# A change to a kernel

A Trainium2 kernel in raw Bass. Each change is traced through the code before it is run; then its result is given, and at the end why.

## The inputs

From the reference program:

~~~python
kernel_name = 'mk_flamingo_gated_d1_seqx_r4_378b94'
~~~

The reference program's inputs, by name, type and shape:

~~~text
x: float32 [16, 256, 256]
ctx_1024: float32 [16, 256, 256]
g_xattn: float32 [1]
g_ffn: float32 [1]
L0_xattn_gamma_media: float32 [256]
L0_xattn_beta_media: float32 [256]
L0_xattn_gamma_lat: float32 [256]
L0_xattn_beta_lat: float32 [256]
L0_xattn_Wq: float32 [256, 1024]
L0_xattn_bq: float32 [1024]
L0_xattn_Wkv: float32 [256, 2048]
L0_xattn_bkv: float32 [2048]
L0_xattn_Wo: float32 [1024, 256]
L0_xattn_bo: float32 [256]
L0_ffn_Wg: float32 [256, 8]
L0_ffn_bg: float32 [8]
L0_ffn_W1: float32 [8, 256, 1024]
L0_ffn_b1: float32 [8, 1024]
L0_ffn_W2: float32 [8, 1024, 256]
L0_ffn_b2: float32 [8, 256]
~~~

## The kernel

This version passes the check below. Parts that the changes do not touch are left out, as marked.

~~~python
from contextlib import ExitStack
import concourse.bass as bass
from concourse import mybir
F32 = mybir.dt.float32
F32R = mybir.dt.float32r
I32 = mybir.dt.int32
U32 = mybir.dt.uint32
ALU = mybir.AluOpType
ACT = mybir.ActivationFunctionType
AX_X = mybir.AxisListType.X
P = 128
B, T, D = 16, 256, 256
H, DH = 8, 128
INNER = H * DH
KEYS = 2 * T
# ... lines 16 to 21 stand in the diff
JT = KEYS // P
STEPS = B * H
TOKENS = B * T
TOK_TILES = TOKENS // P
PAIRS = TOKENS * TOP
ROWS = (PAIRS + E * (P - 1)) // P
# ... lines 28 to 35 left out
EARLY = sum(HOME_TILES)
EARLY_B = 14
assert EARLY_B * T * TOP // E > HOME_TILES[0] * TILE
assert -(-EARLY_B * T * (TOP - 1) // (E - 1)) >= HOME_TILES[1] * TILE
HOME_SUB = [n * SUB for n in HOME_TILES]
EARLY_SUB = EARLY * SUB
LATE_SUB = ROWS - EARLY_SUB
LATE_WIDE = SUB * (WIDE - EARLY)
# ... lines 44 to 49 stand in the diff
FT = F // P
PB = 2
PARTS = FT // PB
# ... lines 53 to 59 left out
def blocks_of(t):
    return PB if t < WIDE else 2 * PB
# ... lines 62 to 65 left out
N_RAW, N_PH, N_HS, N_HT, N_XT, N_XG, N_YO = 2, 3, 2, 3, 2, 2, 2
N_W1S = PARTS
LAG = 2
# ... lines 69 to 75 stand in the diff
G_STEP = 4
E_STEP = 5
# ... lines 78 to 82 left out
W2_STEPS = {STEPS - 1: (0, 1), STEPS: (2, 3)}
NAMES_STEP = 14
# ... lines 85 to 91 stand in the diff
        if i + 1 < STEPS:
            units += [("k", i + 1), ("q", i + 1)]
        m, w = (i - 1) // JT + 1, (i - 1) % JT
# ... lines 95 to 108 left out
    after = [(kind, B - 1) for kind in "tgr"]
# ... lines 110 to 112 left out
        self.eng, self.sem, self.n = eng, sem, 0
    def mark(self, instruction):
        self.n += 1
        instruction.then_inc(self.sem, 1)
    def wait(self):
        self.eng.wait_ge(self.sem, self.n)
# ... lines 119 to 123 left out
def build(nc, A):
    before, steps, after = plan_units()
    order = before + [u for s in steps for u in s] + after
    number = {u: n for n, u in enumerate(order)}
    hi_order = [u for u in order if u[0] in "kqvo"]
    hi_number = {u: n for n, u in enumerate(hi_order)}
    read_number = {u: n for group in ("zt", "kqvogr")
                   for n, u in enumerate(u for u in order if u[0] in group)}
    with ExitStack() as top:
        def sem(name):
            return top.enter_context(nc.semaphore(name))
        def alloc(stack, name, shape, dt=F32):
            return stack.enter_context(nc.sbuf_tensor(name, shape, dt))
# ... lines 137 to 139 left out
        ident = alloc(top, "ident", [P, P])
        iota8 = alloc(top, "iota8", [P, E])
        lane = alloc(top, "lane", [P, 1])
        lists = dict(
            ids=alloc(top, "ids", [P, TOK_TILES]),
            place=alloc(top, "place", [P, TOP * TT], I32),
            row=alloc(top, "row", [P, 1], I32),
            rowslot=alloc(top, "rowslot", [P, 1]),
            rowexp=alloc(top, "rowexp", [P, 1]),
            token=alloc(top, "token", [P, ROWS], I32),
            early_names=alloc(top, "early_names", [P, EARLY_SUB]),
            expert=alloc(top, "expert", [P, ROWS], I32),
            slot=alloc(top, "slot", [P, ROWS], I32),
# ... lines 153 to 159 stand in the diff
            order_f=alloc(top, "order_f", [P, E]),
            order_i=alloc(top, "order_i", [P, E], I32),
            is_place=alloc(top, "is_place", [P, E, E]),
            begin=alloc(top, "begin", [P, SEGMENTS]),
        )
        pair = ("hi", "lo")
# ... lines 166 to 197 left out
        dram = dict(
            xhat=nc.dram_tensor("xhat_rows", (TOKENS + P, ROW), F32, kind="Internal").ap(),
            lists=nc.dram_tensor("expert_lists", (LISTS, P), F32, kind="Internal").ap(),
        )
        with ExitStack() as first:
            zt = alloc(first, "zt", [P, KD, KEYS])
            z = alloc(first, "z", [P, JT, D])
            kvt0 = [alloc(first, f"kvt0_{s}", [P, KD, KEYS], F32R) for s in pair]
            wkv = [alloc(first, f"wkv_{s}", [P, KD, 2 * INNER], F32R) for s in pair]
# ... lines 207 to 220 stand in the diff
                qt=[[alloc(first, f"qt{i}_{s}", [P, T], F32R) for s in pair] for i in range(2)],
                ot=[[alloc(first, f"ot{i}_{s}", [P, T], F32R) for s in pair] for i in range(2)],
                wo=[alloc(first, f"wo_{s}", [P, H, D], F32R) for s in pair],
            )
            programs = {}
            layer(nc, programs, A, sem, alloc, space, early, step, work, lists, ident, iota8, lane, dram,
                  before, steps, after, number, hi_number, read_number, LATE_BYTES)
        with nc.Block() as block:
            @block.sync
            def _(sp):
# ... lines 231 to 243 left out
def layer(nc, programs, A, sem, alloc, space, early, step, work, lists, ident, iota8, lane, dram,
# ... lines 245 to 249 left out
    with ExitStack() as ctx:
        late_used = 0
        def sb(name, shape, dt=F32):
            return alloc(ctx, name, shape, dt)
        def late(name, shape, dt=F32):
            nonlocal late_used
            width = 4
            for n in shape[1:]:
                width *= n
# ... lines 259 to 272 stand in the diff
        tgate = late("tgate", [P, 2])
        minus_half = late("minus_half", [P, 4])
        x_raw0 = late("x_raw0", [P, TT, D])
        stats = {"c": late("stats_c", [P, 4, 6])}
        mv_c = late("mv_c", [P, TT, 2])
        ve = {"c": late("ve_c", [P, 4])}
        rs_c = late("rs_c", [P, TT])
# ... lines 280 to 312 left out
        length = late("length", [P, SEGMENTS])
        end = late("end", [P, SEGMENTS])
        zero = late("zero", [P, SEGMENTS])
        offset = late("offset", [P, SEGMENTS])
        jump = late("jump", [P, SEGMENTS - 1])
        place_jump = late("place_jump", [P, SEGMENTS - 1])
        gone = late("gone", [P, SEGMENTS - 1])
        gone_by = late("gone_by", [P, SEGMENTS - 1])
        skipped = late("skipped", [P, 1])
        space(ctx, "unused_late", late_bytes - late_used)
        x2_0 = sb("x2_0", [P, TT, D])
# ... lines 324 to 345 stand in the diff
            ring = [bank(f"ring{i}") for i in range(RING)]
            score = [bank(f"score{i}") for i in range(TT)]
            turn = [bank(f"turn{i}") for i in range(2)]
            proj = bank("proj")
# ... lines 350 to 355 left out
            py = [over[last_o], bank("py1")]
            routing = over[spare]
        order = before + [u for s in steps for u in s] + after
        def bank_of(n):
            return ring[spare] if order[n] in after else ring[n % RING]
# ... lines 361 to 374 stand in the diff
        s_read = sem("unit_read")
        s_aread = sem("unit_read_act")
# ... lines 377 to 379 left out
        s_rsum = sem("rsum")
        s_norm = sem("norm")
# ... lines 382 to 390 stand in the diff
        s_rowst = [sem(f"rows_stored{i}") for i in range(2)]
        s_pad, s_listed, s_row = sem("padding_rows"), sem("listed"), sem("row_ready")
        s_padz, s_chosen, s_place, s_routing = sem("padding_zero"), sem("chosen"), sem("places"), sem("routing_consts")
        s_dve, s_pool = sem("dve_self"), sem("pool_self")
# ... lines 395 to 401 stand in the diff
        s_flat, s_th = sem("flat_read"), sem("hidden_turned")
# ... lines 403 to 407 left out
        s_ph, s_silu, s_hhi, s_hlo = sem("hidden"), sem("hidden_act"), sem("ht_hi"), sem("ht_lo")
# ... lines 409 to 467 left out
        def read_int(eng, tensor, column, top):
            return eng.value_load(tensor[0:1, column:column + 1], min_val=0, max_val=top)
        def expert_of(eng, t):
# ... lines 471 to 508 stand in the diff
                if c >= 3:
                    sp.wait_ge(s_x2, c - 2)
# ... lines 511 to 538 stand in the diff
            sp.dma_start(gate[:, 0:1], A["g_xattn"].partition_broadcast(P)).then_inc(s_small, 16)
            sp.dma_start(gate[:, 1:2], A["g_ffn"].partition_broadcast(P)).then_inc(s_small, 16)
            sp.wait_ge(s_padz, 1)
            sp.dma_start(dram["xhat"][TOKENS:, :], rows[0][:, 0, :]).then_inc(s_pad, 16)
            sp.dma_start(A["out"][TOKENS:, :], rows[0][:, 0, 0:D]).then_inc(s_pad, 16)
            sp.wait_ge(s_routing, N_ROUTING)
            for r in range(0, LISTS, P):
# ... lines 546 to 555 stand in the diff
                             A["L0_ffn_W2"][bass.ds(e, 1), :, :].rearrange("o (g p) d -> p (o g) d", p=P))\
# ... lines 557 to 603 left out
            sp.dma_start(b2[:, :], A["L0_ffn_b2"].rearrange("e d -> (e d)").partition_broadcast(P)).then_inc(s_b2, 16)
# ... lines 605 to 608 left out
        def _(pool):
            own = Later(pool, s_pool)
            pool.memset(ident[:, :], 0.0).then_inc(s_ident0, 1)
            pool.memset(minus_half[:, :], -0.5).then_inc(s_const, 1)
            pool.iota(iota8[:, :], [[1, E]], base=0, channel_multiplier=0,
                      allow_small_or_imprecise_dtypes=True).then_inc(s_const, 1)
            pool.wait_ge(s_ident0, 1)
            pool.affine_select(out=ident[:, :], in_=ident[:, :], compare_op=ALU.not_equal, fill=1.0,
# ... lines 617 to 655 stand in the diff
                if b >= 2:
# ... lines 657 to 662 left out
            def routing_constants():
                def iota(out, base, pattern, per_partition):
                    pool.iota(out, pattern, base=base, channel_multiplier=per_partition,
                              allow_small_or_imprecise_dtypes=True).then_inc(s_routing, 1)
                own.mark(pool.memset(below[:, :], 1.0))
                pool.memset(ones[:, :], 1.0).then_inc(s_routing, 1)
                iota(lane[:, :], 0, [[1, 1]], 1)
                iota(pad_ids[:, :], TOKENS, [[1, P]], 0)
                iota(ids[:, :], 0, [[P, TOK_TILES]], 1)
                own.wait()
                pool.affine_select(out=below[:, :], in_=below[:, :], compare_op=ALU.is_gt, fill=0.0,
                                   base=0, pattern=[[1, P]], channel_multiplier=-1).then_inc(s_routing, 1)
# ... lines 675 to 713 left out
            def scatter(t, s):
# ... lines 715 to 721 left out
                pool.indirect_dma_start(
# ... lines 723 to 741 stand in the diff
                    norm_rows(b - 1)
# ... lines 743 to 773 left out
                    list_tokens(B - 1)
# ... lines 775 to 782 stand in the diff
                act.wait_ge(s_full, n + 1)
                if kind == "k":
                    ins = act.activation(kt[at % 2][0][:, :], src[:, :], ACT.Identity, bias=bk[:, at % H:at % H + 1])
                elif kind == "q":
                    ins = act.activation(qt[at % 2][0][:, :], src[:, 0:T], ACT.Identity, bias=bq[:, at % H:at % H + 1])
                elif kind == "o":
                    ins = act.activation(ot[at % 2][0][:, :], src[:, 0:T], ACT.Identity, bias=bv[:, at % H:at % H + 1])
                else:
                    m, w = at
                    ins = act.activation(v_sb[m % 2][0][:, w, :], src[:, :], ACT.Copy)
                ins.then_inc(s_hi, 1)
# ... lines 794 to 798 left out
            def read_unit(kind, at):
                n = number[kind, at]
                src = bank_of(n)
                act.wait_ge(s_full, n + 1)
                if kind == "z":
                    c, k = at
                    if c:
                        act.wait_ge(s_kvt, c)
                    for s in range(2):
                        last = act.activation(zt[:, k, s * T:(s + 1) * T], src[:, s * T:(s + 1) * T], ACT.Identity,
                                              scale=gamma[:, s, k:k + 1], bias=beta[:, s, k:k + 1])
                else:
                    last = act.activation(x2t[:, :, :], src[:, :].rearrange("p (k t) -> p k t", k=KD), ACT.Copy)
                last.then_inc(s_aread, 1)
# ... lines 813 to 824 left out
            def w1_hi(t, part):
# ... lines 826 to 829 left out
                act.activation(w1s[0][:, part], w1_raw[buffer][:, :, part * PART_W:(part + 1) * PART_W],
                               ACT.Copy).then_inc(s_w1hi, 1)
            def w1_hi_two(t, part):
# ... lines 833 to 835 left out
                act.activation(two_parts(w1s[0], part), raw_parts(t, part), ACT.Copy).then_inc(s_w1hi, 2)
            def silu(n, e):
# ... lines 838 to 843 left out
                    act.wait_ge(s_hlo, n - N_HS + 1)
# ... lines 845 to 851 stand in the diff
                if n >= N_HT:
                    act.wait_ge(s_l2, n - N_HT + 1)
                act.activation(ht[n % N_HT][0][:, :], hs[n % N_HS][:, :], ACT.Copy).then_inc(s_hhi, 1)
# ... lines 855 to 869 stand in the diff
                    for t in range(2):
                        act.wait_ge(s_turn, 2 * (i - 1) + t + 1)
                        act.activation(pt[0][:, 2 * t:2 * t + 2, :],
                                       turn[t][:, :].rearrange("p (j i) -> p j i", j=2), ACT.Copy).then_inc(s_pthi, 1)
# ... lines 874 to 882 left out
                for u in units:
                    if u[0] != "k":
                        hi_part(*u)
                if W1_STEP <= i < W1_STEP + PARTS:
                    w1_hi(0, i - W1_STEP)
# ... lines 888 to 899 stand in the diff
                for q in W2_STEPS.get(i, ()):
# ... lines 901 to 932 left out
        def _(pe):
            def unit(kind, at):
                n = number[kind, at]
                dst = bank_of(n)
                if n >= RING:
# ... lines 938 to 944 stand in the diff
                                       [s[:, k, c0:c0 + width] for s in kvt[b % 2]], k == 0, k == KD - 1)
# ... lines 946 to 951 stand in the diff
                        last = product(pe, dst[:, :], [s[:, k, w * P:(w + 1) * P] for s in kvt[b % 2]],
                                       [s[:, k, c0:c0 + HALF] for s in wkv], k == 0, k == KD - 1)
                elif kind == "o":
                    m, h4 = at // JT, at % JT
                    pe.wait_ge(s_ptlo, 2 * (at + 1))
                    wait_read(pe, ("v", (m, JT - 1)))
# ... lines 958 to 960 left out
                elif kind == "z":
                    c, k = at
                    pe.wait_ge(s_z, c + 1)
# ... lines 964 to 974 left out
                elif kind == "r":
                    pe.wait_ge(s_routing, N_ROUTING)
# ... lines 977 to 980 left out
                else:
                    pe.wait_ge(s_wg, 16)
                    wait_read(pe, ("t", at))
                    for t in range(TT):
                        for k in range(KD):
                            last = pe.matmul(dst[:, t * E:(t + 1) * E], x2t[:, k, t * P:(t + 1) * P],
# ... lines 987 to 993 stand in the diff
                    product(pe, score[t][:, :], [s[:, t * P:(t + 1) * P] for s in qt[n % 2]],
                            [s[:, :] for s in kt[n % 2]], True, True).then_inc(s_score, 1)
# ... lines 996 to 1081 left out
            def turn_names():
                pe.wait_ge(s_names, 16)
                pe.wait_ge(s_diag, 2)
                pe.transpose(routing[:, 0:LATE_SUB], names[0:LATE_SUB, 0:P], ident[0:LATE_SUB, 0:LATE_SUB])\
# ... lines 1086 to 1099 stand in the diff
                    hidden(0)
                if 1 <= i <= STEPS:
# ... lines 1102 to 1104 left out
                if i == STEPS - 1:
                    wait_read(pe, order[number["o", STEPS - 1] - 2])
# ... lines 1107 to 1143 left out
        def _(dve):
            own = Later(dve, s_dve)
            def moments(name, tiles, mv, done, used, turn, at=0):
                dve.wait_ge(used, turn)
                for n, t in enumerate(tiles, at):
                    own.mark(dve.bn_stats(stats[name][:, n, :], t))
                own.wait()
                for n in range(at, at + len(tiles)):
                    last = dve.bn_aggr(mv[:, n, :], stats[name][:, n, :])
                last.then_inc(done, 1)
# ... lines 1154 to 1166 stand in the diff
                if (kind, at) in hi_number:
                    dve.wait_ge(s_hi, hi_number[kind, at] + 1)
                    if kind == "k":
                        hi, lo = kt[at % 2]
                        bias, part = bk[:, at % H:at % H + 1], src[:, :]
                    elif kind == "q":
                        hi, lo = qt[at % 2]
                        bias, part = bq[:, at % H:at % H + 1], src[:, 0:T]
                    elif kind == "o":
                        hi, lo = ot[at % 2]
                        bias, part = bv[:, at % H:at % H + 1], src[:, 0:T]
                    if kind == "v":
                        m, w = at
                        hi, lo = v_sb[m % 2]
                        dve.tensor_tensor(lo[:, w, :], src[:, :], hi[:, w, :].bitcast(F32), ALU.subtract)\
                            .then_inc(s_read, 1)
                    else:
                        dve.scalar_tensor_tensor(out=lo[:, :], in0=part, scalar=bias, in1=hi[:, :].bitcast(F32),
                                                 op0=ALU.add, op1=ALU.subtract).then_inc(s_read, 1)
                    return
                dve.wait_ge(s_full, n + 1)
                if kind == "g":
                    dve.tensor_tensor(gates[:, :, :], src[:, 0:TT * E].rearrange("p (t e) -> p t e", t=TT),
                                      bg[:, :].unsqueeze(1).to_broadcast([P, TT, E]), ALU.add).then_inc(s_read, 1)
                else:
                    dve.tensor_copy(counts[:, :, :, :], src[:, 0:2 * E * TT].rearrange("p (c e t) -> p c e t", c=2, t=TT))\
                        .then_inc(s_read, 1)
# ... lines 1194 to 1385 left out
            def finish(t):
# ... lines 1387 to 1391 left out
                else:
                    e = expert_of(dve, t)
                    if t == EARLY:
                        dve.wait_ge(s_b2, 16)
                    bias = b2[:, bass.ds(e * D, D)]
# ... lines 1397 to 1399 left out
                dve.tensor_tensor(yo[t % N_YO][:, 0:n, :], py[t % 2][:, 0:n * D].rearrange("p (s d) -> p s d", s=n),
                                  bias.unsqueeze(1).to_broadcast([P, n, D]), ALU.add).then_inc(s_pyr, 1)
                dve.wait_ge(s_pyr, t + 1)
                for s in range(n):
                    u = row_of(t) + s
# ... lines 1405 to 1437 stand in the diff
                    maximum(i)
# ... lines 1439 to 1447 left out
                for u in steps[i]:
                    if u[0] in "kq":
                        read_unit(*u)
                if i < STEPS:
                    reciprocal_sum(i)
# ... lines 1453 to 1462 stand in the diff
                        if h == at:
# ... lines 1464 to 1466 left out
                if i == GATHER_STEP - 1:
                    dve.wait_ge(s_early_names, 32)
                    dve.tensor_copy(token[:, 0:EARLY_SUB], early_names[:, :]).then_inc(s_early_token, 1)
# ... lines 1470 to 1540 left out
~~~

## The check

Each version is built for the chip and then run in the instruction-level simulator with its race detector on. The run must end, and the outputs must be finite and agree with the reference within bounds. A version can fail by a data race, a semaphore race, a deadlock, NaN or inf, wrong values, a read of memory that it has not written, or a refusal by the build. The simulator fills memory that was never written with NaN and refuses most reads of bytes that still belong to an earlier tile. The race detector takes semaphore waits and drains, with what follows from them, as order. Queue order serves between TensorE's matmuls and transposes, except in the row-tile case below; on another engine it does not order a compute instruction's write after an earlier compute instruction's read, whatever the distance. It also counts as data races, when nothing orders them, two engines on one PSUM bank and 32-partition quadrant, reads included; two matmuls from different row tiles of one tiling mode into one bank and quadrant; and two Pool instructions in which different Q7 cores both read or both write the same 16 partitions, the cores being counted from each operand's start partition. A wait on an engine's compute instruction covers its earlier compute instructions. Most reads of SBUF or PSUM bytes last written under another tensor's name are refused, padding included.

## Change 1, to the kernel above

~~~diff
--- before.py
+++ after.py
@@ -16,6 +16,7 @@
 E, F, TOP = 8, 1024, 2
 TEMP = 1.0 + 1e-06
 EPS = 1e-5
+VECS = 4 * (D // 128) + 3 * H + 8 * 8
 SCALE = float(DH) ** -0.5
 KD = D // P
 TT = T // P
@@ -44,6 +45,8 @@
 LIST_TILES = TOKENS // P
 LISTS = E * LIST_TILES + LATE_SUB
 HALF = INNER // 2
+FIRST_HEADS = 2
+FIRST_W = FIRST_HEADS * DH
 GAP = E
 ODD = E + 1
 SEGMENTS = 2 * E + 2
@@ -69,7 +72,6 @@
 LEAD = 2
 RING = 3
 A_STEP = 3
-B_STEP = 0
 Z_STEP = 2
 R_STEP = 1
 T_STEP = 3
@@ -85,7 +87,7 @@
 X_TURN = ({step_of(t) + (t < WIDE) for t in range(1, N_TILES - 1) if t + 1 != EARLY} | {step_of(EARLY) - 1})
 X_SPLIT = {step_of(t) + 2 for t in range(WIDE) if t + 1 != EARLY} | {step_of(EARLY) - 1}
 def plan_units():
-    before = [("z", (0, k)) for k in range(KD)] + [("k", 0), ("q", 0)] + [("v", (0, w)) for w in range(JT)]
+    before = [("z", (0, k)) for k in range(KD)] + [("q", 0), ("k", 0)] + [("v", (0, w)) for w in range(JT)]
     steps = []
     for i in range(STEPS + 2):
         units = []
@@ -153,7 +155,7 @@
             wcol=alloc(top, "wcol", [P, ROWS]),
             wjunk=alloc(top, "wjunk", [P, E]),
             warm=alloc(top, "warm", [P, E]),
-            b1t=alloc(top, "b1t", [P, E * FT]),
+            vecs=alloc(top, "vecs", [P, VECS]),
             most=alloc(top, "most", [P, 8]),
             most_at=alloc(top, "most_at", [P, 8], U32),
             home=alloc(top, "home", [P, 2]),
@@ -207,14 +209,16 @@
             wq = [alloc(first, f"wq_{s}", [P, KD, INNER], F32R) for s in pair]
             kvt1 = [alloc(first, f"kvt1_{s}", [P, KD, KEYS], F32R) for s in pair]
             early = dict(zt=zt, z=z, wkv=wkv, wq=wq, kvt=[kvt0, kvt1])
+            step = dict(v_sb=[[alloc(first, f"v0_{s}", [P, JT, HALF], F32R) for s in pair]])
             with ExitStack() as raws:
-                step = dict(
-                    kv_raw=alloc(raws, "kv_raw", [P, KD, 2 * INNER]),
-                    q_raw=alloc(raws, "q_raw", [P, KD, INNER]),
-                    o_raw=alloc(raws, "o_raw", [P, H, D]),
+                step["raw"] = dict(
+                    k0=alloc(raws, "k0_raw", [P, KD, FIRST_W]),
+                    q0=alloc(raws, "q0_raw", [P, KD, FIRST_W]),
+                    v0=alloc(raws, "v0_raw", [P, KD, HALF]),
+                    v1=alloc(raws, "v1_raw", [P, KD, HALF]),
                 )
+            step["v_sb"].append([alloc(first, f"v1_{s}", [P, JT, HALF], F32R) for s in pair])
             step.update(
-                v_sb=[[alloc(first, f"v{i}_{s}", [P, JT, HALF], F32R) for s in pair] for i in range(2)],
                 pt=[alloc(first, f"pt_{s}", [P, JT, T], F32R) for s in pair],
                 probs=[alloc(first, f"probs{i}", [P, TT, KEYS]) for i in range(2)],
                 kt=[[alloc(first, f"kt{i}_{s}", [P, KEYS], F32R) for s in pair] for i in range(2)],
@@ -259,14 +263,9 @@
             late_used += -(-width // 32) * 32
             return sb(name, shape, dt)
         wkv, wq, kvt, zt, z = (early[n] for n in ("wkv", "wq", "kvt", "zt", "z"))
-        kv_raw, q_raw, o_raw, v_sb, pt, probs, kt, qt, ot, wo = (
-            step[n] for n in ("kv_raw", "q_raw", "o_raw", "v_sb", "pt", "probs", "kt", "qt", "ot", "wo"))
+        raw, v_sb, pt, probs, kt, qt, ot, wo = (
+            step[n] for n in ("raw", "v_sb", "pt", "probs", "kt", "qt", "ot", "wo"))
         wg = late("wg", [P, KD, E])
-        bq = late("bq", [P, H])
-        bk = late("bk", [P, H])
-        bv = late("bv", [P, H])
-        gamma = late("gamma", [P, 2, KD])
-        beta = late("beta", [P, 2, KD])
         bo = late("bo", [P, D])
         bg = late("bg", [P, E])
         gate = late("gate", [P, 2])
@@ -324,22 +323,26 @@
         rows0 = sb("rows0", [P, TT, ROW])
         x_raw = [x_raw0] + [sb(f"x_raw{i}", [P, TT, D]) for i in (1, 2)]
         c_raw = [sb(f"c_raw{i}", [P, TT, D]) for i in range(2)]
-        xh = sb("xh", [P, TT, D])
-        stats.update({n: sb("stats_" + n, [P, 4, 6]) for n in "ab"})
+        stats["a"] = sb("stats_a", [P, 4, 6])
         mv_a = sb("mv_a", [P, 4, 2])
-        mv_b = sb("mv_b", [P, TT, 2])
-        ve.update({n: sb("ve_" + n, [P, 4]) for n in "ab"})
+        ve["a"] = sb("ve_a", [P, 4])
         rs_a = sb("rs_a", [P, 4])
-        rs_b = sb("rs_b", [P, TT])
         pad_ids = sb("pad_ids", [P, P])
+        vec_rows = sb("vec_rows", [P, P])
+        raw.update(k1=sb("k1_raw", [P, KD, INNER - FIRST_W]), q1=sb("q1_raw", [P, KD, INNER - FIRST_W]),
+                   o0=sb("o0_raw", [P, H // 2, D]), o1=sb("o1_raw", [P, H // 2, D]))
         x2, rows = [x2_0, x2_1], [rows0, rows1]
-        (ids, place, row, rowslot, rowexp, token, early_names, expert, slot, wcol, wjunk, warm, b1t, most, most_at, home, order_f,
+        (ids, place, row, rowslot, rowexp, token, early_names, expert, slot, wcol, wjunk, warm, vecs, most, most_at, home, order_f,
          order_i, is_place, begin) = (lists[n] for n in (
-             "ids", "place", "row", "rowslot", "rowexp", "token", "early_names", "expert", "slot", "wcol", "wjunk", "warm", "b1t",
+             "ids", "place", "row", "rowslot", "rowexp", "token", "early_names", "expert", "slot", "wcol", "wjunk", "warm", "vecs",
              "most", "most_at", "home", "order_f", "order_i", "is_place", "begin"))
         (w2, hs, names, home_b2, expf, diag, ht, xt, flat, yo, b2, w1_raw, xg, w1s, w2_raw) = (
             work[n] for n in ("w2", "hs", "names", "home_b2", "expf", "diag", "ht", "xt", "flat", "yo", "b2",
                               "w1_raw", "xg", "w1s", "w2_raw"))
+        vec_from = [A["L0_xattn_" + n] for n in ("gamma_media", "gamma_lat", "beta_media", "beta_lat", "bq", "bkv")]
+        gamma, beta = (vecs[:, c:c + 2 * KD].rearrange("p (s k) -> p s k", s=2) for c in (0, 2 * KD))
+        BQ, BK, BV, B1 = (4 * KD + c * H for c in range(4))
+        bq, bk, bv = (vecs[:, c:c + H] for c in (BQ, BK, BV))
         with ExitStack() as banks:
             def bank(name):
                 return banks.enter_context(nc.psum_tensor(name, [P, 512], F32))
@@ -361,14 +364,15 @@
         def turned_bank(t):
             return px[t % 2] if t else routing
         s_ident0, s_ident, s_const = sem("ident0"), sem("ident_ready"), sem("const")
-        s_affine, s_bias, s_small = sem("affine_in"), sem("bias_in"), sem("small_in")
+        s_vec, s_vt, s_vecs, s_small = sem("vectors_in"), sem("vectors_turned"), sem("vectors"), sem("small_in")
         s_win = {name: sem(name + "_in") for name in ("k0", "k1", "q0", "q1", "v0", "v1", "o0", "o1")}
         s_x = [sem(f"x_in{i}") for i in range(3)]
         s_c = [sem(f"c_in{i}") for i in range(2)]
         s_wg = sem("wg_in")
         s_whi = sem("weights_hi")
         s_wlo = {"dve": sem("weights_lo_dve"), "pool": sem("weights_lo_pool")}
-        s_kvt0 = sem("kvt0_hi")
+        s_ve0, s_rs0 = sem("ve0"), sem("rs0")
+        s_z0, s_zt0, s_lat0, s_kvl0 = sem("z0_latents"), sem("z0_turned"), sem("zt0_latents"), sem("kvt0_latents")
         s_tg = sem("tanh_gate")
         s_full = sem("unit_full")
         s_hi = sem("unit_hi")
@@ -382,9 +386,9 @@
         s_turn = sem("turned")
         s_pthi, s_ptlo = sem("pt_hi"), sem("pt_lo")
         s_proj, s_projr = sem("projected"), sem("projection_read")
-        s_mva, s_mvb, s_mvc = sem("mv_a"), sem("mv_b"), sem("mv_c")
-        s_rsa, s_rsb, s_rsc = sem("rs_a"), sem("rs_b"), sem("rs_c")
-        s_cused, s_xh, s_z = sem("media_used"), sem("xh_ready"), sem("z_ready")
+        s_mva, s_mvc = sem("mv_a"), sem("mv_c")
+        s_rsa, s_rsc = sem("rs_a"), sem("rs_c")
+        s_z = sem("z_ready")
         s_kvt, s_xn = sem("kvt_ready"), sem("xn_rows")
         s_x2, s_rows, s_gap, s_egap = sem("x2"), sem("rows"), sem("gap"), sem("egap")
         s_x2st = [sem(f"x2_stored{i}") for i in range(2)]
@@ -395,7 +399,7 @@
         s_early, s_early_names, s_early_token = sem("home_known"), sem("early_names_in"), sem("early_tokens")
         s_w1 = [sem(f"w1_in{i}") for i in range(N_RAW)]
         s_w2 = [sem(f"w2_in{i}") for i in range(E)]
-        s_b1, s_b2, s_home_b2 = sem("b1_in"), sem("b2_in"), sem("home_b2_in")
+        s_b2, s_home_b2 = sem("b2_in"), sem("home_b2_in")
         N_GN = N_XG * SUB
         s_g = [sem(f"gathered{i}") for i in range(N_XG)]
         s_gn = [sem(f"gathered_narrow{i}") for i in range(N_GN)]
@@ -471,38 +475,39 @@
             return read_int(eng, order_i, home_of(t), E - 1) if t < EARLY else read_int(eng, expert, row_of(t), E - 1)
         N_ROUTING = 5
         N_PAD = 2 + -(-LISTS // P)
-        N_AFFINE, N_BIAS, N_SMALL = 4, 3, 4
+        N_VEC, N_SMALL = 7, 4
         def wait_read(eng, unit):
             eng.wait_ge(s_aread if unit[0] in "zt" else s_read, read_number[unit] + 1)
         ov = A["out"][0:TOKENS, :].rearrange("(b t p) d -> b p t d", t=TT, p=P)
         rv = dram["xhat"][0:TOKENS, :].rearrange("(b t p) d -> b p t d", t=TT, p=P)
-        pieces = []
-        for c, name in enumerate("kv"):
-            cols = slice(c * INNER, (c + 1) * INNER)
-            for k in range(KD):
-                pieces.append((name + str(k), A["L0_xattn_Wkv"][k * P:(k + 1) * P, cols], kv_raw[:, k, cols],
-                               [w[:, k, cols] for w in wkv], "dve" if name == "k" else "pool"))
-        for k in range(KD):
-            pieces.insert(KD + k, ("q" + str(k), A["L0_xattn_Wq"][k * P:(k + 1) * P, :], q_raw[:, k, :],
-                                   [w[:, k, :] for w in wq], "dve"))
+        def columns(name, at, width, by):
+            w, of, c0 = {"k": ("L0_xattn_Wkv", wkv, 0), "q": ("L0_xattn_Wq", wq, 0),
+                         "v": ("L0_xattn_Wkv", wkv, INNER)}[name[0]]
+            cols = slice(c0 + at, c0 + at + width)
+            return name, A[w][:, cols].rearrange("(k p) c -> p k c", p=P), raw[name], [s[:, :, cols] for s in of], by
+        rest = INNER - FIRST_W
+        pieces = [columns("k0", 0, FIRST_W, "pool"), columns("q0", 0, FIRST_W, "pool"),
+                  columns("v0", 0, HALF, "dve"), columns("k1", FIRST_W, rest, "pool"),
+                  columns("q1", FIRST_W, rest, "dve"), columns("v1", HALF, HALF, "pool")]
         for c in range(2):
             heads = slice(c * H // 2, (c + 1) * H // 2)
             pieces.append(("o" + str(c), A["L0_xattn_Wo"][c * INNER // 2:(c + 1) * INNER // 2, :]
-                           .rearrange("(h p) n -> p h n", p=P), o_raw[:, heads, :], [w[:, heads, :] for w in wo], "dve"))
-        def hi_weights(act, kinds):
-            for name, _, raw, (hi, _), _ in pieces:
-                if name[0] in kinds:
+                           .rearrange("(h p) n -> p h n", p=P), raw["o" + str(c)], [w[:, heads, :] for w in wo], "dve"))
+        def hi_weights(act, *names):
+            for name, _, r, (hi, _), _ in pieces:
+                if name in names:
                     act.wait_ge(s_win[name], 16)
-                    act.activation(hi, raw, ACT.Copy).then_inc(s_whi, 1)
-        def lo_weights(eng, who, kind):
-            for n, (name, _, raw, (hi, lo), by) in enumerate(pieces):
-                if name[0] == kind and by == who:
+                    act.activation(hi, r[:, :, :], ACT.Copy).then_inc(s_whi, 1)
+        def lo_weights(eng, who, *names):
+            for n, (name, _, r, (hi, lo), by) in enumerate(pieces):
+                if name in names:
+                    assert by == who
                     eng.wait_ge(s_whi, n + 1)
-                    eng.tensor_tensor(lo, raw, hi.bitcast(F32), ALU.subtract).then_inc(s_wlo[who], 1)
-        def weights_split(eng, kind):
+                    eng.tensor_tensor(lo, r[:, :, :], hi.bitcast(F32), ALU.subtract).then_inc(s_wlo[who], 1)
+        def weights_split(eng, name):
             by = [p[4] for p in pieces]
-            last = max(n for n, p in enumerate(pieces) if p[0][0] == kind)
-            eng.wait_ge(s_wlo[by[last]], by[:last + 1].count(by[last]))
+            n = [p[0] for p in pieces].index(name)
+            eng.wait_ge(s_wlo[by[n]], by[:n + 1].count(by[n]))
         @program("sync")
         def _(sp):
             def load(c):
@@ -511,28 +516,17 @@
                 sp.dma_start(x_raw[c % 3][:, :, :],
                              A["x"][c].rearrange("(t p) d -> p t d", p=P)).then_inc(s_x[c % 3], 16)
                 if c >= 2:
-                    sp.wait_ge(s_cused, c - 1)
+                    sp.wait_ge(s_z, c - 1)
                 sp.dma_start(c_raw[c % 2][:, :, :],
                              A["ctx_1024"][c].rearrange("(t p) d -> p t d", p=P)).then_inc(s_c[c % 2], 16)
-            def load_weights(kinds):
-                for name, src, raw, _, _ in pieces:
-                    if name[0] in kinds:
-                        sp.dma_start(raw, src).then_inc(s_win[name], 16)
+            def load_weights(*names):
+                for name, src, r, _, _ in pieces:
+                    if name in names:
+                        sp.dma_start(r[:, :, :], src).then_inc(s_win[name], 16)
             load(0)
-            load_weights("k")
-            with nc.allow_non_contiguous_dma(reason="columns of vectors"):
-                for k, (g, b_) in enumerate((("gamma_media", "beta_media"), ("gamma_lat", "beta_lat"))):
-                    sp.dma_start(gamma[:, k, :], A["L0_xattn_" + g].rearrange("(k p) -> p k", p=P)).then_inc(s_affine, 16)
-                    sp.dma_start(beta[:, k, :], A["L0_xattn_" + b_].rearrange("(k p) -> p k", p=P)).then_inc(s_affine, 16)
-            load_weights("q")
-            with nc.allow_non_contiguous_dma(reason="columns of vectors"):
-                bkv = A["L0_xattn_bkv"]
-                sp.dma_start(bk[:, :], bkv[0:INNER].rearrange("(h p) -> p h", p=P)).then_inc(s_bias, 16)
-                sp.dma_start(bq[:, :], A["L0_xattn_bq"].rearrange("(h p) -> p h", p=P)).then_inc(s_bias, 16)
-                sp.dma_start(bv[:, :], bkv[INNER:].rearrange("(h p) -> p h", p=P)).then_inc(s_bias, 16)
-            load_weights("v")
+            load_weights("k0", "q0", "v0", "k1", "q1", "v1")
             load(1)
-            load_weights("o")
+            load_weights("o0", "o1")
             sp.dma_start(wg[:, :, :], A["L0_ffn_Wg"].rearrange("(k p) e -> p k e", p=P)).then_inc(s_wg, 16)
             sp.dma_start(bo[:, :], A["L0_xattn_bo"].partition_broadcast(P)).then_inc(s_small, 16)
             sp.dma_start(bg[:, :], A["L0_ffn_bg"].partition_broadcast(P)).then_inc(s_small, 16)
@@ -546,10 +540,6 @@
                 n = min(P, LISTS - r)
                 sp.dma_start(dram["lists"][r:r + n, :], pad_ids[0:n, :]).then_inc(s_pad, 16)
             load(2)
-            with nc.allow_non_contiguous_dma(reason="hidden units on the partitions"):
-                for e in range(E):
-                    sp.dma_start(b1t[:, e * FT:(e + 1) * FT], A["L0_ffn_b1"][e].rearrange("(g p) -> p g", p=P))\
-                        .then_inc(s_b1, 16)
             def load_w2(at):
                 e = read_int(sp, order_i, at, E - 1)
                 sp.dma_start(w2_raw[:, at, :, :],
@@ -617,39 +607,31 @@
                                base=0, pattern=[[-1, P]], channel_multiplier=1).then_inc(s_ident, 1)
             pool.wait_ge(s_const, 2)
             pool.memset(rows[0][:, 0, :], 0.0).then_inc(s_padz, 1)
-            def rstd(norm, out, mv, n, ready, count, done):
-                pool.wait_ge(ready, count)
-                own.mark(pool.tensor_scalar(ve[norm][:, 0:n], mv[:, 0:n, 1], EPS, 1.0, ALU.add, ALU.mult))
+            def pow_rstd(norm, out, n, done):
                 own.wait()
                 pool.tensor_tensor(out[:, 0:n], ve[norm][:, 0:n], minus_half[:, 0:n], ALU.pow).then_inc(done, 1)
             def negate(mv):
                 own.mark(pool.tensor_scalar(mv[:, :, 0], mv[:, :, 0], -1.0, 0.0, ALU.mult, ALU.add))
             def norm(out, src, mv, rs, n):
                 return pool.tensor_scalar(out, src, mv[:, n, 0:1], rs[:, n:n + 1], ALU.add, ALU.mult)
-            def prepare_a(c):
-                rstd("a", rs_a, mv_a, 4, s_mva, 2 * (c + 1), s_rsa)
+            def prepare(c):
+                pool.wait_ge(s_mva, 2 * (c + 1))
+                own.mark(pool.tensor_scalar(ve["a"][:, 0:TT], mv_a[:, 0:TT, 1], 1.0 + EPS, EPS * EPS, ALU.mult, ALU.add))
+                own.mark(pool.tensor_scalar(ve["a"][:, TT:2 * TT], mv_a[:, TT:2 * TT, 1], EPS, 1.0, ALU.add, ALU.mult))
+                pow_rstd("a", rs_a, 4, s_rsa)
                 negate(mv_a)
                 own.wait()
-                pool.wait_ge(s_rsa, c + 1)
-                if c:
-                    pool.wait_ge(s_mvb, c)
-                    pool.wait_ge(s_full, number["z", (c - 1, KD - 1)] + 1)
+                pool.wait_ge(s_rsa, c)
+                pool.wait_ge(s_full, number["z", (c - 1, KD - 1)] + 1)
                 for t in range(TT):
-                    last = norm(xh[:, t, :], x_raw[c % 3][:, t, :], mv_a, rs_a, t)
-                last.then_inc(s_xh, 1)
+                    norm(z[:, TT + t, :], x_raw[c % 3][:, t, :], mv_a, rs_a, t)
                 for t in range(TT):
                     last = norm(z[:, t, :], c_raw[c % 2][:, t, :], mv_a, rs_a, TT + t)
-                last.then_inc(s_cused, 1)
-            def prepare_b(c):
-                rstd("b", rs_b, mv_b, TT, s_mvb, c + 1, s_rsb)
-                negate(mv_b)
-                own.wait()
-                pool.wait_ge(s_rsb, c + 1)
-                for t in range(TT):
-                    last = norm(z[:, TT + t, :], xh[:, t, :], mv_b, rs_b, t)
                 last.then_inc(s_z, 1)
             def norm_rows(b):
-                rstd("c", rs_c, mv_c, TT, s_mvc, b + 1, s_rsc)
+                pool.wait_ge(s_mvc, b + 1)
+                own.mark(pool.tensor_scalar(ve["c"][:, 0:TT], mv_c[:, 0:TT, 1], EPS, 1.0, ALU.add, ALU.mult))
+                pow_rstd("c", rs_c, TT, s_rsc)
                 negate(mv_c)
                 own.wait()
                 pool.wait_ge(s_rsc, b + 1)
@@ -723,19 +705,20 @@
                     out=A["out"], out_offset=bass.IndirectOffsetOnAxis(ap=token[:, u:u + 1].bitcast(U32), axis=0),
                     in_=yo[t % N_YO][:, s, :], in_offset=None, compute_op=ALU.add,
                 ).then_inc(s_add, 16)
-            prepare_a(0)
-            prepare_b(0)
-            lo_weights(pool, "pool", "v")
-            routing_constants()
-            prepare_a(1)
+            for c in range(2):
+                cols = slice(TT * c, TT * (c + 1))
+                pool.wait_ge(s_ve0, c + 1)
+                pool.tensor_tensor(rs_a[:, cols], ve["a"][:, cols], minus_half[:, cols], ALU.pow).then_inc(s_rs0, 1)
+            lo_weights(pool, "pool", "k0", "q0", "k1", "v1")
             for i in range(STEPS + 2):
                 b, h = i // H, i % H
                 if i < STEPS:
                     normalise(i)
+                if i == 0:
+                    prepare(1)
+                    routing_constants()
                 if h == A_STEP and b + 2 < B:
-                    prepare_a(b + 2)
-                if h == B_STEP and b + 1 < B:
-                    prepare_b(b + 1)
+                    prepare(b + 2)
                 if h == Z_STEP and b + 1 < B:
                     split_kv(b + 1)
                 if h == R_STEP and 1 <= b < B:
@@ -775,8 +758,12 @@
             pool.wait_ge(s_add, 16 * ROWS)
         @program("scalar")
         def _(act):
-            hi_weights(act, "kqv")
-            act.wait_ge(s_affine, 16 * N_AFFINE)
+            row = 0
+            for source in vec_from:
+                n = source.shape[0] // P
+                act.dma_start(vec_rows[row:row + n, :], source.rearrange("(g p) -> g p", p=P)).then_inc(s_vec, 16)
+                row += n
+            act.dma_start(vec_rows[B1:VECS, :], A["L0_ffn_b1"].rearrange("e (g p) -> (e g) p", p=P)).then_inc(s_vec, 16)
             def hi_part(kind, at):
                 n = number[kind, at]
                 src = bank_of(n)
@@ -845,7 +832,7 @@
                 for g in range(blocks_of(t)):
                     last = act.activation(by_step(hs[n % N_HS], t)[:, g, :],
                                           by_step(ph[n % N_PH] if t < WIDE else turned_of(n), t)[:, g, :], ACT.Silu,
-                                          bias=b1t[:, bass.ds(e * FT + (blocks_of(t) * j + g), 1)])
+                                          bias=vecs[:, bass.ds(e * FT + (B1 + blocks_of(t) * j + g), 1)])
                 last.then_inc(s_silu, 1)
             def hi_h(n):
                 act.wait_ge(s_silu, n + 1)
@@ -855,15 +842,27 @@
             def exp_gap(b):
                 act.wait_ge(s_gap, b + 1)
                 act.activation(egap[:, :], gap[:, :], ACT.Exp).then_inc(s_egap, 1)
-            for n, u in enumerate(before):
-                if n == KD:
-                    act.wait_ge(s_aread, KD)
-                    act.activation(kvt[0][0][:, :, :], zt[:, :, :], ACT.Copy).then_inc(s_kvt0, 1)
-                    hi_weights(act, "o")
-                    act.wait_ge(s_bias, 16 * N_BIAS)
-                hi_part(*u) if u in hi_number else read_unit(*u)
-            act.wait_ge(s_small, 16 * N_SMALL)
-            act.activation(tgate[:, :], gate[:, :], ACT.Tanh).then_inc(s_tg, 1)
+            def first_turned(out, half):
+                cols = slice(half * T, (half + 1) * T)
+                for k in range(KD):
+                    last = act.activation(out[:, k, cols], ring[k][:, cols], ACT.Identity,
+                                          scale=gamma[:, half, k:k + 1], bias=beta[:, half, k:k + 1])
+                return last
+            hi_weights(act, "k0", "q0")
+            act.wait_ge(s_vt, 1)
+            act.activation(vecs[:, :], proj[:, 0:VECS], ACT.Copy).then_inc(s_vecs, 1)
+            act.wait_ge(s_vecs, 1)
+            act.wait_ge(s_zt0, 1)
+            first_turned(kvt[0][0], 1)
+            first_turned(zt, 1).then_inc(s_lat0, 1)
+            act.wait_ge(s_full, KD)
+            first_turned(kvt[0][0], 0).then_inc(s_aread, KD)
+            hi_weights(act, "v0")
+            for u in before[KD:]:
+                hi_part(*u)
+                for unit, name in ((("k", 0), "k1"), (("v", (0, 0)), "q1"), (("v", (0, 2)), "v1")):
+                    if u == unit:
+                        hi_weights(act, name)
             for i in range(STEPS + 2):
                 units = [u for u in steps[i] if u in hi_number]
                 if 1 <= i <= STEPS:
@@ -888,12 +887,16 @@
                 for u in steps[i]:
                     if u[0] in "zt":
                         read_unit(*u)
+                if i == 0:
+                    hi_weights(act, "o0", "o1")
+                if i == 1:
+                    act.wait_ge(s_small, 16 * N_SMALL)
+                    act.activation(tgate[:, :], gate[:, :], ACT.Tanh).then_inc(s_tg, 1)
                 if i % H == E_STEP and 1 <= i // H < B:
                     exp_gap(i // H - 1)
                 if i == STEPS - 1:
                     hi_x(0)
                     e = expert_of(act, 0)
-                    act.wait_ge(s_b1, 16 * E)
                     act.wait_ge(s_x2st[0], 16 * (B // 2))
                     act.wait_ge(s_rowst[0], 16 * (B // 2))
                     act.activation(warm[:, :], iota8[:, :], ACT.Silu).then_inc(s_warm, 1)
@@ -938,7 +941,12 @@
                     wait_read(pe, order[n - RING])
                 if kind in "kq":
                     b, h = at // H, at % H
-                    pe.wait_ge(s_kvt, b + 1)
+                    if at in (0, FIRST_HEADS):
+                        weights_split(pe, kind + str(int(at > 0)))
+                    if (kind, at) == ("q", 0):
+                        pe.wait_ge(s_kvl0, 1)
+                    else:
+                        pe.wait_ge(s_kvt, b + 1)
                     w, c0, width = (wkv, 0, KEYS) if kind == "k" else (wq, T, T)
                     for k in range(KD):
                         last = product(pe, dst[:, 0:width], [s[:, k, h * DH:(h + 1) * DH] for s in w],
@@ -946,6 +954,8 @@
                 elif kind == "v":
                     m, w = at
                     b, half = m // 2, m % 2
+                    if at in ((0, 0), (1, 0)):
+                        weights_split(pe, kind + str(m))
                     pe.wait_ge(s_kvt, b + 1)
                     c0 = INNER + half * HALF
                     for k in range(KD):
@@ -987,7 +997,7 @@
                                              wg[:, k, :], start=k == 0, stop=k == KD - 1)
                 last.then_inc(s_full, 1)
             def scores(n):
-                wait_read(pe, ("q", n))
+                wait_read(pe, ("q" if n else "k", n))
                 if n:
                     pe.wait_ge(s_exp, TT * n)
                 for t in range(TT):
@@ -1086,14 +1096,24 @@
                     .then_inc(s_turned, 1)
                 pe.matmul(routing[:, P:P + 2 * LATE_SUB], ones[0:LATE_SUB, :],
                           diag[0:LATE_SUB, :, :].rearrange("p c r -> p (c r)"), start=True, stop=True)                    .then_inc(s_turned, 1)
+            def turn_first(j0):
+                for k in range(KD):
+                    for j in range(j0, j0 + TT):
+                        last = pe.transpose(ring[k][:, j * P:(j + 1) * P], z[:, j, k * P:(k + 1) * P], ident[:, :])
+                return last
             pe.wait_ge(s_ident, 1)
-            for u in before:
-                if u[0] != "z":
-                    weights_split(pe, u[0])
+            pe.wait_ge(s_vec, 16 * N_VEC)
+            pe.transpose(proj[:, 0:VECS], vec_rows[0:VECS, :], ident[0:VECS, 0:VECS]).then_inc(s_vt, 1)
+            pe.wait_ge(s_z0, 1)
+            turn_first(TT).then_inc(s_zt0, 1)
+            pe.wait_ge(s_z, 1)
+            turn_first(0).then_inc(s_full, KD)
+            for u in before[KD:]:
                 unit(*u)
             for i in range(STEPS + 2):
-                if i == 1:
-                    weights_split(pe, "o")
+                if i == 2:
+                    weights_split(pe, "o0")
+                    weights_split(pe, "o1")
                 if i < STEPS:
                     scores(i)
                 if i == STEPS:
@@ -1154,13 +1174,10 @@
             def prepare_a(c, only=None):
                 if only != 1:
                     dve.wait_ge(s_x[c % 3], 16 * (c // 3 + 1))
-                    moments("a", [x_raw[c % 3][:, t, :] for t in range(TT)], mv_a, s_mva, s_cused, c)
+                    moments("a", [x_raw[c % 3][:, t, :] for t in range(TT)], mv_a, s_mva, s_z, c)
                 if only != 0:
                     dve.wait_ge(s_c[c % 2], 16 * (c // 2 + 1))
-                    moments("a", [c_raw[c % 2][:, t, :] for t in range(TT)], mv_a, s_mva, s_cused, c, TT)
-            def prepare_b(c):
-                dve.wait_ge(s_xh, c + 1)
-                moments("b", [xh[:, t, :] for t in range(TT)], mv_b, s_mvb, s_z, c)
+                    moments("a", [c_raw[c % 2][:, t, :] for t in range(TT)], mv_a, s_mva, s_z, c, TT)
             def read_unit(kind, at):
                 n = number[kind, at]
                 src = bank_of(n)
@@ -1405,33 +1422,55 @@
                     dve.wait_ge(s_w, u + 1)
                     dve.tensor_scalar(yo[t % N_YO][:, s, :], yo[t % N_YO][:, s, :], wcol[:, u:u + 1], None, ALU.mult)\
                         .then_inc(s_yo, 1)
-            prepare_a(0)
-            lo_weights(dve, "dve", "k")
-            prepare_b(0)
-            lo_weights(dve, "dve", "q")
-            dve.wait_ge(s_kvt0, 1)
-            dve.tensor_tensor(kvt[0][1][:, :, :], zt[:, :, :], kvt[0][0][:, :, :].bitcast(F32), ALU.subtract)\
+            def first_spread(half, scale, add):
+                cols = slice(half, half + TT)
+                dve.wait_ge(s_mva, half // TT + 1)
+                dve.tensor_scalar(ve["a"][:, cols], mv_a[:, cols, 1], scale, add, ALU.mult, ALU.add).then_inc(s_ve0, 1)
+            def first_rows(half, source):
+                dve.wait_ge(s_rs0, half // TT + 1)
+                for t in range(TT):
+                    last = dve.tensor_scalar(z[:, (TT + t) if half == 0 else t, :], source[:, t, :],
+                                             mv_a[:, half + t, 0:1], rs_a[:, half + t:half + t + 1],
+                                             ALU.subtract, ALU.mult)
+                return last
+            prepare_a(0, 0)
+            first_spread(0, 1.0 + EPS, EPS * EPS)
+            prepare_a(0, 1)
+            first_spread(TT, 1.0, EPS)
+            first_rows(0, x_raw[0]).then_inc(s_z0, 1)
+            first_rows(TT, c_raw[0]).then_inc(s_z, 1)
+            dve.wait_ge(s_lat0, 1)
+            dve.tensor_tensor(kvt[0][1][:, :, T:KEYS], zt[:, :, T:KEYS], kvt[0][0][:, :, T:KEYS].bitcast(F32),
+                              ALU.subtract).then_inc(s_kvl0, 1)
+            dve.wait_ge(s_vecs, 1)
+            dve.wait_ge(s_full, KD)
+            for k in range(KD):
+                own.mark(dve.tensor_scalar(zt[:, k, 0:T], ring[k][:, 0:T], gamma[:, 0, k:k + 1], beta[:, 0, k:k + 1],
+                                           ALU.mult, ALU.add))
+            own.wait()
+            dve.wait_ge(s_aread, KD)
+            dve.tensor_tensor(kvt[0][1][:, :, 0:T], zt[:, :, 0:T], kvt[0][0][:, :, 0:T].bitcast(F32), ALU.subtract)\
                 .then_inc(s_kvt, 1)
-            prepare_a(1)
-            lo_weights(dve, "dve", "o")
-            dve.wait_ge(s_bias, 16 * N_BIAS)
-            for u in before:
-                if u[0] not in "zt":
-                    read_unit(*u)
-            dve.wait_ge(s_small, 16 * N_SMALL)
-            dve.wait_ge(s_tg, 1)
-            dve.wait_ge(s_const, 2)
-            dve.wait_ge(s_routing, N_ROUTING)
-            own.mark(dve.memset(zero[:, :], 0.0))
-            own.mark(dve.memset(length[:, :], 0.0))
-            own.mark(dve.memset(begin[:, :], float(E * LIST_TILES)))
-            own.mark(dve.memset(place_jump[:, :], 1.0))
-            own.wait()
-            own.mark(dve.memset(place_jump[:, GAP - 1:GAP], 0.0))
-            own.mark(dve.memset(place_jump[:, GAP:GAP + 1], 1.0 - E))
-            own.mark(dve.memset(place_jump[:, SEGMENTS - 2:SEGMENTS - 1], 0.0))
-            own.mark(dve.tensor_scalar(start[:, :], iota8[:, :], float(LIST_TILES * P), None, ALU.mult))
-            own.wait()
+            lo_weights(dve, "dve", "v0")
+            for u in before[KD:]:
+                read_unit(*u)
+                if u == ("v", (0, 1)):
+                    lo_weights(dve, "dve", "q1")
+            def constants():
+                dve.wait_ge(s_small, 16 * N_SMALL)
+                dve.wait_ge(s_tg, 1)
+                dve.wait_ge(s_const, 2)
+                dve.wait_ge(s_routing, N_ROUTING)
+                own.mark(dve.memset(zero[:, :], 0.0))
+                own.mark(dve.memset(length[:, :], 0.0))
+                own.mark(dve.memset(begin[:, :], float(E * LIST_TILES)))
+                own.mark(dve.memset(place_jump[:, :], 1.0))
+                own.wait()
+                own.mark(dve.memset(place_jump[:, GAP - 1:GAP], 0.0))
+                own.mark(dve.memset(place_jump[:, GAP:GAP + 1], 1.0 - E))
+                own.mark(dve.memset(place_jump[:, SEGMENTS - 2:SEGMENTS - 1], 0.0))
+                own.mark(dve.tensor_scalar(start[:, :], iota8[:, :], float(LIST_TILES * P), None, ALU.mult))
+                own.wait()
             for i in range(STEPS + 2):
                 b, h = i // H, i % H
                 if i < STEPS:
@@ -1453,10 +1492,13 @@
                 for u in steps[i]:
                     if u[0] in "vogr":
                         read_unit(*u)
+                if i == 0:
+                    prepare_a(1)
+                    lo_weights(dve, "dve", "o0", "o1")
+                if i == 1:
+                    constants()
                 if h in (A_STEP - 1, A_STEP) and b + 2 < B:
                     prepare_a(b + 2, h - A_STEP + 1)
-                if h == B_STEP and b + 1 < B:
-                    prepare_b(b + 1)
                 if 1 <= b < B:
                     for at, part in ((R_STEP, residual), (G_STEP, largest), (E_STEP, choose), (W_STEP, weigh),
                                      (L_STEP, find_places)):
~~~

### Trace

1. The diff, hunk by hunk.
- Constants: VECS = 4·2 + 24 + 64 = 96, FIRST_HEADS 2, FIRST_W 256; B_STEP goes; `before` puts ("q",0) ahead of ("k",0).
- Tensors: `b1t` becomes `vecs` [128,96]. The raw weights are split into k0, q0, v0, v1, which share space with `v1_*`, and k1, q1, o0, o1, which are new `sb` tensors. `vec_rows` is added. `xh` and the "b" statistics go.
- Semaphores: s_vec, s_vt, s_vecs, s_ve0, s_rs0, s_z0, s_zt0, s_lat0 and s_kvl0 are added. s_affine, s_bias, s_b1, s_kvt0, s_mvb, s_rsb, s_cused and s_xh go.
- SP: weight pieces are loaded by name, and the column-vector loads go.
- Pool: `prepare(c)` merges the two norms. At the start Pool does only the two `pow` halves and its lo splits.
- ACT: seven vector DMAs, copy of `proj` to `vecs`, `first_turned` out of ring[0] and ring[1], weight splits between units.
- PE: transpose of `vec_rows` into `proj`, `turn_first` in two halves into ring[0] and ring[1], weight waits inside `unit`.
- DVE: `first_spread`, `first_rows`, its own affine out of ring[k], later constants.

2. Are the vector rows indexed correctly? Gammas and betas take rows 0–7, bq 8–15, bkv 16–31, b1 32–95. BQ, BK, BV, B1 = 8, 16, 24, 32. The largest silu index is 7·8 + 32 + 7 = 95. The count is six sources plus b1 = 7 = N_VEC, and PE waits for 112. The transpose takes [96,128] to [128,96] with a 96×96 identity. This closes.

3. Is the merged norm right? Normalising x twice gives var + eps·(var + eps) under the root, which is var·(1+EPS) + EPS². `first_spread(0, 1.0 + EPS, EPS * EPS)` and Pool's line both give that. The DVE form subtracts the raw mean; `prepare` negates and adds. The values agree.

4. Weight order. s_whi is counted k0, q0, v0, k1, q1, v1, o0, o1. ACT issues k0 and q0 first, v0 after s_full, k1 after ("k",0), q1 after ("v",(0,0)), v1 after ("v",(0,2)). This follows the piece order. Pool's counts are k0 1, q0 2, k1 3, v1 4; DVE's are v0 1, q1 2, o0 3, o1 4. Unit ("q",0) needs Pool 2 and s_kvl0. DVE reaches lo v0 after s_kvt, and PE's v unit waits for both. Could these wait in a circle? ("k",0) needs nothing from k1, v(0,0) nothing from q1, and q1's lo follows v(0,1), whose hi part precedes no missing weight. No cycle appears.

5. First trip on PE, around the ring banks. `bank_of(0)` = ring[0] and `bank_of(1)` = ring[1], matching `ring[k]`. Each bank tensor is [P,512] F32, 2 KiB per partition: one whole PSUM bank.
PE: `pe.wait_ge(s_z0, 1)`, then `turn_first(TT)` writes columns 256–511 of ring[0] and ring[1] and increments s_zt0. Next come `pe.wait_ge(s_z, 1)` and `turn_first(0)`, which writes columns 0–255 of the same two banks.
ACT: `act.wait_ge(s_zt0, 1)`, `first_turned(kvt[0][0], 1)` and `first_turned(zt, 1).then_inc(s_lat0, 1)`. That is four activations reading columns 256–511 of ring[0] and ring[1].

6. Is ACT's read ordered before PE's second write? The write needs s_z ≥ 1. The first increment of s_z is DVE's `first_rows(TT, c_raw[0]).then_inc(s_z, 1)`. Before it DVE waits for the x and ctx loads, s_mva 1 and 2, and s_rs0 1 and 2. s_rs0 comes from Pool after s_ve0, which is DVE's. None of these depends on ACT's four activations. DVE's `dve.wait_ge(s_lat0, 1)` stands after the s_z increment, and PE never waits on s_lat0 before `turn_first(0)`. PE's earlier waits are s_ident, s_vec and s_z0; s_vec covers only DMAs.
The other direction does not help either: ACT's first half waits only for s_zt0, which does not cover `turn_first(0)`.
So PE writes and ACT reads ring[0] on all four quadrants unordered, and ring[1] likewise. The columns differ, but the Trainium skill's PSUM page says the collision goes by bank and 32-partition quadrant, disjoint columns included. The suspicion stands as a PSUM bank conflict.

7. The next readers of the same banks. After `act.wait_ge(s_full, KD)` ACT runs `first_turned(kvt[0][0], 0)`, reading ring[0] and ring[1]. DVE, after `s_lat0`, `s_vecs` and `dve.wait_ge(s_full, KD)`, runs the two `tensor_scalar` instructions on `ring[k][:, 0:T]`. Its `dve.wait_ge(s_aread, KD)` comes after those reads, so ACT's second half and DVE's reads have no order between them. The PSUM page counts a ScalarE read against a VectorE read as a collision, and the check includes reads. This is a second conflict, independent of the first.

8. Later reuse of the ring. ("q",0) is n = 2, ring[2]. ("k",0) is n = 3, ring[0]: it waits for s_aread ≥ 1, met by the increment of KD, and for s_kvt 1, which follows DVE's reads. ("v",(0,0)), ring[1], is covered the same way. `proj` is rewritten only after PE has waited for s_kvl0, which follows s_lat0, itself after ACT's copy to `vecs`. These close.

9. z and the statistics for batch 1. DVE's `moments` for c = 1 waits for s_z ≥ 1, which covers `first_rows`. Pool's `prepare(1)` waits for s_mva 4, s_rsa 1 and s_full ≥ 2 before it writes z. Later trips wait for the matching z unit. Closed.

10. Raw space under `v1_*`. The raws are 2 + 2 + 4 + 4 = 12 KiB under 16 KiB of v1 tensors. Their first writer is ACT's hi part of ("v",(1,0)), after s_full of that unit, and PE issued it after `weights_split` for v1. Pool's count 4 covers k0, q0, k1 and v1; DVE's v0 split was waited for at ("v",(0,0)). Ordered.
The new k1, q1, o0 and o1 tensors add 6 + 6 + 4 + 4 = 20 KiB to `sb`, less `xh` and small ones. The rest of the layout is left out, so a total cannot be formed; a refusal for space remains possible but has no printed support.

11. Operand legality. Transposes go to F32 PSUM; ACT and DVE read PSUM and write SBUF; Pool touches only SBUF. The `tensor_scalar` instructions with pointer scalars have one tensor input each. Nothing illegal is printed.

12. Weighing. Step 6 holds on every schedule, since no wait links ACT's latent-half reads with PE's context-half transposes in the same banks. Step 7 adds an ACT and DVE read pair. Both stand at the very start of the run, before any output. The values and semaphore counts traced are consistent, and no deadlock shows. The forecast is a data race, first met as a PSUM bank conflict on ring[0] or ring[1].

Verdict before the run: it fails with a data race (chance of passing: 5 in 100).

### Result

The version failed with a data race.

~~~text
PsumBankConflict: PSUM bank conflict (core 0): Activation READ(ring0) and the earlier PE WRITE(ring0) both use PSUM bank 0, partitions 0-31, and nothing orders them: the earlier instruction is PE instruction #7 and engine Activation is only synchronized with PE instructions through #5.
Prior Instruction I-8794 :  PE Matmult out=[dt.float32@ring0_set+128:[[512, 128], [1, 128]]] in=[dt.float32@ident_set:[[128, 128], [1, 128]], dt.float32@z_set+256:[[1024, 128], [1, 128]]] start_tensor_calc=True stop_tensor_calc=True is_transpose=True tile_size=(128, 128) tile_position=(0, 0) 
Current Instruction I-2742 : ACT Activation wait:S[z0_turned]>=1 out=[dt.float32r@kvt0_hi_set+256:[[1024, 128], [1, 256]]] in=[dt.float32@ring0_set+256:[[512, 128], [1, 256]], dt.float32@vecs_set+6:[[96, 128], [1, 1]], dt.float32@vecs_set+2:[[96, 128], [1, 1]], 0] func=ActivationFunctionType.Identity 
~~~

## Trying a fix

Step 6 found this: Activation's READ(ring0) after `z0_turned` is the latent half, I-8794 the context transpose of `turn_first(0)`; ACT is synchronized with PE only through #5. PE needs `s_lat0`; DVE's `ring[k]` reads need `s_aread` first, the second pair.

~~~diff
--- before.py
+++ after.py
@@ -1108,4 +1108,5 @@
             turn_first(TT).then_inc(s_zt0, 1)
             pe.wait_ge(s_z, 1)
+            pe.wait_ge(s_lat0, 1)
             turn_first(0).then_inc(s_full, KD)
             for u in before[KD:]:
@@ -1445,9 +1446,9 @@
             dve.wait_ge(s_vecs, 1)
             dve.wait_ge(s_full, KD)
+            dve.wait_ge(s_aread, KD)
             for k in range(KD):
                 own.mark(dve.tensor_scalar(zt[:, k, 0:T], ring[k][:, 0:T], gamma[:, 0, k:k + 1], beta[:, 0, k:k + 1],
                                            ALU.mult, ALU.add))
             own.wait()
-            dve.wait_ge(s_aread, KD)
             dve.tensor_tensor(kvt[0][1][:, :, 0:T], zt[:, :, 0:T], kvt[0][0][:, :, 0:T].bitcast(F32), ALU.subtract)\
                 .then_inc(s_kvt, 1)
~~~

The wait on `s_lat0` puts all four latent reads before the context transposes, and the moved wait puts ACT's context reads before DVE's. ACT reaches `s_lat0` from `s_vt` and `s_zt0`, both issued earlier by PE, and reaches `s_aread` without DVE's `s_kvt`, so no circle forms. Counts and space stay unchanged. The remaining risk is a later race in the reordered start or in left-out lines that the first message hid. Chance of passing: 82 in 100.

The patched version passed the check.

The run confirms that the patched order passes the check; the patched version was not run on a chip. The patch cures both pairs. It gives up the overlap of PE's media-half transposes with ACT's latent reads, and that of ACT's and DVE's media-half reads. Other PSUM banks for the halves would be another place to mend the first. The `s_aread` move was not tested alone, so no run proves it needed.

## Why change 1 failed

The Trainium skill's PSUM page decides both pairs: two engines on one bank and quadrant need an order between them, reads and disjoint columns included. Before the change both halves of batch 0 for each `k` came through one z unit, ACT alone read that unit's bank after `s_full`, and DVE took its operands from SBUF.

A chip could be harmed too, wherever the PE writes and the ACT reads overlap in time: the PSUM page measures TensorE-write against ScalarE-read on one bank and quadrant as `PSUM_COLLISION`, disjoint columns included, with reads mostly wrong where the streams overlap. This version was not run on a chip.

The trace in hindsight. The forecast was right, and step 6 decided it. Step 7's second fault, ACT's media half against DVE's `tensor_scalar` on `ring[k]`, is real by the code but no message names it; the patched version orders that pair as well.

Step 1 is false in "At the start Pool does only the two `pow` halves and its lo splits": the printed memsets, iota and affine_select come before them. Nothing rested on it. Step 10 left the space total open; the message comes from a run, so the build did not refuse.

To carry over. When a producer's output is split so a reader can start on the first half, check that the second half goes to a different PSUM bank or 32-partition quadrant, or waits for that reader, since disjoint columns of one bank and quadrant still collide.
